# Rescheduled software pipeline: early second-hidden-layer matmuls, a split matmul/Gelu step, and explicit activation-table preload instructions

A Trainium2 kernel in raw Bass, reviewed for correctness before it was run.

## The reference

~~~python
import numpy as np
import jax
import jax.numpy as jnp
def _softmax(x, axis=-1):
    return jax.nn.softmax(x, axis=axis)
def _gelu(x):
    return jax.nn.gelu(x, approximate=True)
def _silu(x):
    return jax.nn.silu(x)
def _sigmoid(x):
    return jax.nn.sigmoid(x)
def _layernorm(x, axis=-1, eps=1e-05):
    m = jnp.mean(x, axis=axis, keepdims=True)
    v = jnp.var(x, axis=axis, keepdims=True)
    return (x - m) / jnp.sqrt(v + eps)
def _scatter_add(tgt, idx, src, axis=0):
    return tgt.at[idx].add(src)
def _segment_sum(src, seg, n):
    return jax.ops.segment_sum(src, seg, n)
kernel_name = 'mk_seq_postln_d1_jaxref_r4_1cc643'
def setup_inputs(seed: int=0):
    np.random.seed(seed)
    _w = jnp.asarray
    def _L0_attn_setup():
        import jax, jax.numpy as jnp
        import numpy as np
        B, T, C = (4, 512, 256)
        H = 16
        D = C // H
        key = jax.random.key(seed)
        k1, k2, k3, k4, k5 = jax.random.split(key, 5)
        s = 0.02
        return {'x': jax.random.normal(k1, (B, T, C), dtype=jnp.float32), 'Wqkv': jax.random.normal(k2, (C, 3 * C), dtype=jnp.float32) * s, 'bqkv': jnp.zeros((3 * C,), dtype=jnp.float32), 'Wout': jax.random.normal(k3, (C, C), dtype=jnp.float32) * s, 'bout': jnp.zeros((C,), dtype=jnp.float32)}
    _L0_attn_in = _L0_attn_setup()
    def _L0_ffn_setup():
        import jax, jax.numpy as jnp
        import numpy as np
        D_IN, D_HID = (256, 1024)
        def _ternary(key, shape):
            return jax.random.randint(key, shape, -1, 2).astype(jnp.float32)
        def _tlin(x, w, s):
            return jnp.einsum('bsi,oi->bso', x, w) * s
        key = jax.random.key(seed)
        ks = jax.random.split(key, 12)
        inv = lambda fan: 1.0 / np.sqrt(fan).astype(np.float32)
        return {'x': jax.random.normal(ks[0], (4, 512, D_IN), dtype=jnp.float32), 'w1_w': _ternary(ks[1], (D_HID, D_IN)), 'w1_s': jax.random.uniform(ks[2], (D_HID,), dtype=jnp.float32) * inv(D_IN), 'w2_w': _ternary(ks[3], (D_HID, D_IN)), 'w2_s': jax.random.uniform(ks[4], (D_HID,), dtype=jnp.float32) * inv(D_IN), 'h1_w': _ternary(ks[5], (D_HID, D_HID)), 'h1_s': jax.random.uniform(ks[6], (D_HID,), dtype=jnp.float32) * inv(D_HID), 'h2_w': _ternary(ks[7], (D_HID, D_HID)), 'h2_s': jax.random.uniform(ks[8], (D_HID,), dtype=jnp.float32) * inv(D_HID), 'w3_w': _ternary(ks[9], (D_IN, D_HID)), 'w3_s': jax.random.uniform(ks[10], (D_IN,), dtype=jnp.float32) * inv(D_HID)}
    _L0_ffn_in = _L0_ffn_setup()
    _d = {'L0_attn_x': _L0_attn_in['x'], 'L0_attn_Wqkv': _L0_attn_in['Wqkv'], 'L0_attn_bqkv': _L0_attn_in['bqkv'], 'L0_attn_Wout': _L0_attn_in['Wout'], 'L0_attn_bout': _L0_attn_in['bout'], 'L0_ffn_w1_w': _L0_ffn_in['w1_w'], 'L0_ffn_w1_s': _L0_ffn_in['w1_s'], 'L0_ffn_w2_w': _L0_ffn_in['w2_w'], 'L0_ffn_w2_s': _L0_ffn_in['w2_s'], 'L0_ffn_h1_w': _L0_ffn_in['h1_w'], 'L0_ffn_h1_s': _L0_ffn_in['h1_s'], 'L0_ffn_h2_w': _L0_ffn_in['h2_w'], 'L0_ffn_h2_s': _L0_ffn_in['h2_s'], 'L0_ffn_w3_w': _L0_ffn_in['w3_w'], 'L0_ffn_w3_s': _L0_ffn_in['w3_s']}
    _x0 = _d['L0_attn_x']
    _d['L0_attn_x'] = jax.random.normal(jax.random.fold_in(jax.random.key(seed), 1), (16, 512, 256), dtype=_x0.dtype)
    del _x0
    return _d
def reference(L0_attn_x, L0_attn_Wqkv, L0_attn_bqkv, L0_attn_Wout, L0_attn_bout, L0_ffn_w1_w, L0_ffn_w1_s, L0_ffn_w2_w, L0_ffn_w2_s, L0_ffn_h1_w, L0_ffn_h1_s, L0_ffn_h2_w, L0_ffn_h2_s, L0_ffn_w3_w, L0_ffn_w3_s):
    def _L0_attn_ref(x, Wqkv, bqkv, Wout, bout):
        import jax, jax.numpy as jnp
        import numpy as np
        B, T, C = (4, 512, 256)
        H = 16
        D = C // H
        b, t, c = x.shape
        scale = D ** (-0.5)
        qkv = x @ Wqkv + bqkv
        qkv = qkv.reshape(b, t, 3, H, D)
        q = qkv[:, :, 0].transpose(0, 2, 1, 3)
        k = qkv[:, :, 1].transpose(0, 2, 1, 3)
        v = qkv[:, :, 2].transpose(0, 2, 1, 3)
        att = jnp.einsum('bhqd,bhkd->bhqk', q, k) * scale
        causal = jnp.tril(jnp.ones((t, t), dtype=bool))
        att = jnp.where(causal, att, -jnp.inf)
        att = jax.nn.softmax(att, axis=-1)
        y = jnp.einsum('bhqk,bhkd->bhqd', att, v)
        y = y.transpose(0, 2, 1, 3).reshape(b, t, c)
        return y @ Wout + bout
    def _L0_ffn_ref(x, w1_w, w1_s, w2_w, w2_s, h1_w, h1_s, h2_w, h2_s, w3_w, w3_s):
        import jax, jax.numpy as jnp
        import numpy as np
        D_IN, D_HID = (256, 1024)
        def _ternary(key, shape):
            return jax.random.randint(key, shape, -1, 2).astype(jnp.float32)
        def _tlin(x, w, s):
            return jnp.einsum('bsi,oi->bso', x, w) * s
        h = jax.nn.silu(_tlin(x, w1_w, w1_s)) * _tlin(x, w2_w, w2_s)
        h = jax.nn.gelu(_tlin(h, h1_w, h1_s), approximate=False)
        h = jax.nn.gelu(_tlin(h, h2_w, h2_s), approximate=False)
        return _tlin(h, w3_w, w3_s)
    x = L0_attn_x
    x = _layernorm(x + _L0_attn_ref(x, L0_attn_Wqkv, L0_attn_bqkv, L0_attn_Wout, L0_attn_bout), axis=-1)
    x = _layernorm(x + _L0_ffn_ref(x, L0_ffn_w1_w, L0_ffn_w1_s, L0_ffn_w2_w, L0_ffn_w2_s, L0_ffn_h1_w, L0_ffn_h1_s, L0_ffn_h2_w, L0_ffn_h2_s, L0_ffn_w3_w, L0_ffn_w3_s), axis=-1)
    return x
_drawn_inputs = setup_inputs
def setup_inputs(seed=0):
    import zlib
    import numpy as np
    out = dict(_drawn_inputs(seed))
    spreads = {'L0_attn_bqkv': (0.0, 0.1), 'L0_attn_bout': (0.0, 0.1)}
    factors = {'L0_attn_Wqkv': 4.786,
     'L0_ffn_w1_w': 8.0,
     'L0_ffn_w1_s': 8.0,
     'L0_ffn_w2_w': 8.0,
     'L0_ffn_w2_s': 8.0,
     'L0_ffn_h1_w': 8.0,
     'L0_ffn_h1_s': 8.0,
     'L0_ffn_h2_w': 8.0,
     'L0_ffn_h2_s': 8.0,
     'L0_ffn_w3_w': 8.0,
     'L0_ffn_w3_s': 8.0}
    for name, (base, spread) in spreads.items():
        noise = np.random.default_rng([zlib.crc32(name.encode()), seed]).standard_normal(out[name].shape)
        drawn = base * np.exp(spread * noise) if base else spread * noise
        out[name] = jnp.asarray(drawn.astype(out[name].dtype))
    for name, factor in factors.items():
        out[name] = (out[name] * factor).astype(out[name].dtype)
    return out
~~~

## The kernel before

This version passed the check below.

Parts that the change does not touch are left out, as marked.

~~~python
from contextlib import ExitStack
import numpy as np
import concourse.bass as bass
from concourse import mybir
F32 = mybir.dt.float32
F32R = mybir.dt.float32r
BF16 = mybir.dt.bfloat16
I32 = mybir.dt.int32
ACT = mybir.ActivationFunctionType
ALU = mybir.AluOpType
AX_X = mybir.AxisListType.X
P = 128
B, T, C = 16, 512, 256
H = 16
D = C // H
HID = 1024
SCALE = float(D) ** -0.5
EPS = 1e-5
NEG = -3.0e38
LOW_CHUNK = 2048
LOW_BITS = 0xFFF
CB = C // P
KB = HID // P
TB = T // P
HALF = T // 2
G = 4
NG = H // G
PAIRS = G // 2
PARTS = 4
SROWS = PARTS * D
NM_ROWS = 32 + G
VW = D + 1
NP_BUF = 4
MISC = 3
def plan_iteration():
    steps = []
    def add(kind, off, *args):
        steps.append((kind, off, args))
    def exps(g, between):
        e = 0
        for kt in range(TB):
            for p in range(PAIRS):
                add("exp", 0, g, kt, p)
                steps.extend(between.get(e, []))
                e += 1
            if kt:
                add("pv", 0, g, kt - 1)
    def last_pv(g):
        add("pv", 0, g, TB - 1)
        add("o_out", 0, g)
        add("stack", 0 if g + 2 < NG else 1, (g + 2) % NG)
    def hidden(layer, off, half, after):
        for j in range(KB):
            add(layer, off, half, j)
            if "pv" in after.get(j, []):
                last_pv(after[j][1])
                steps.extend(after[j][2:])
            else:
                steps.extend(after.get(j, []))
            add("h_rest", off, layer, half, j)
    def maxes(off, g):
        return [("max", off, (g, t, p)) for t in reversed(range(TB)) for p in range(PAIRS)]
    def gated(off, half, at, others):
        between = {e: list(more) for e, more in others.items()}
        for e, n in at:
            between.setdefault(e, []).append(("gu", off, (half, n)))
            if n:
                between[e].append(("ffn_hi", off, (half, n - 1)))
        return between
    m = maxes(0, 1)
    add("y", -1, 0)
    exps(0, {0: [("y", -1, (1,))], 2: [("ln1_stats", -1, ())], 3: [("qk", 0, (3,))], 4: [m[0]], 5: [m[1]], 6: [m[2]]})
    hidden("h2", -2, 1, {0: ["pv", 0, m[3]], 1: [m[4]], 2: [m[5]], 3: [m[6], m[7]], 4: [("neg_max", 0, (1,))]})
    add("ffn_out", -2, 1)
    add("ln1", -1)
    add("ln2_stats", -2, 1)
    add("load_xT", 1)
    m = maxes(0, 2)
    steps.append(m[0])
    exps(1, gated(-1, 0, [(3, 0), (4, 1), (4, 2), (5, 3), (5, 4), (6, 5), (7, 6), (7, 7)],
                  {0: [m[1]], 1: [("x1_turn", -1, (0,))], 2: [("x1_turn", -1, (1,)), ("ln2", -2, (1,))]}))
    add("load_x", 0)
    steps.append(m[2])
    add("ffn_hi", -1, 0, KB - 1)
    last_pv(1)
    hidden("h1", -1, 0, {0: [m[3]], 1: [m[4]], 2: [m[5]], 3: [m[6], m[7]], 4: [("neg_max", 0, (2,))]})
    m = maxes(0, 3)
    add("qk", 1, 0)
    exps(2, {e + 2: [m[e]] for e in range(4)})
    hidden("h2", -1, 0, {0: ["pv", 2, m[4]], 1: [m[5]], 2: [m[6], m[7]], 3: [("neg_max", 0, (3,)), ("qk", 1, (1,))]})
    add("ffn_out", -1, 0)
    add("ln2_stats", -1, 0)
    m = maxes(1, 0)
    add("gu", -1, 1, 0)
    exps(3, gated(-1, 1, [(1, 1), (2, 2), (3, 3), (4, 4), (5, 5), (6, 6), (7, 7)], {3: [("ln2", -1, (0,))]}))
    steps.append(m[0])
    add("ffn_hi", -1, 1, KB - 1)
    last_pv(3)
    add("qk", 1, 2)
    hidden("h1", -1, 1, {0: [m[1], ("v", 1, (0,)), ("den", 0, ())], 1: [m[2], ("v", 1, (1,))],
                         2: [m[3], ("v", 1, (2,)), ("rec_save", 0, ())], 3: [m[4], ("v", 1, (3,)), ("rec_load", 0, ())],
                         4: [m[5], m[6], m[7]], 5: [("neg_max", 1, (0,))], 7: [("den_turn", 0, ())]})
    return steps
STEPS = plan_iteration()
BANKED = [s for s in STEPS if s[0] in
          ("qk", "v", "gu", "h1", "h2", "ffn_out", "y", "x1_turn", "neg_max")]
def ring_banks():
    at, banks = 0, {}
    for kind, off, args in STEPS:
        n = 2 if kind == "den_turn" else 1 if (kind, off, args) in BANKED else 0
        for m in range(n):
            key = (kind, off, args + (m,)) if kind == "den_turn" else (kind, off, args)
            banks[key] = at % MISC
            at += 1
    return banks
BANKS = ring_banks()
def steps_of(i):
    return [s for s in STEPS if i is None or 0 <= i + s[1] < B]
def over(nc, base, name, shape, dt):
    return nc.alloc_sbuf_tensor_at(name, shape, dt, offset=base)
def build(nc, x, xT, w_qk, w_v, w_out, w_ffn, cols_in, b_out, s3, out):
    with ExitStack() as ctx:
        def sb(name, shape, dt=F32):
            return ctx.enter_context(nc.sbuf_tensor(name, shape, dt))
        def psum(name, shape):
            return ctx.enter_context(nc.psum_tensor(name, shape, F32))
        def sem(name):
            return ctx.enter_context(nc.semaphore(name))
        def dram(name, shape):
            return nc.dram_tensor(name, shape, F32, kind="Internal").ap()
        W1 = sb("W1", [P, CB, HID], F32R)
        W2 = sb("W2", [P, CB, HID], F32R)
        H1 = sb("H1", [P, KB, HID], F32R)
        H2 = sb("H2", [P, KB, HID], F32R)
        W3 = sb("W3", [P, KB, C], F32R)
        FFN = (W1, W2, H1, H2, W3)
# ... lines 137 to 144 left out
        low_at = nc.sbuf_base
        Xhi = sb("Xhi", [P, KB, HALF], F32R)
        low = over(nc, low_at, "low_bits", [P, LOW_CHUNK], I32)
        Xlo = sb("Xlo", [P, KB, HALF], F32R)
        Yhi = sb("Yhi", [P, KB, HALF], F32R)
        Ylo = sb("Ylo", [P, KB, HALF], F32R)
        x1Thi = sb("x1Thi", [P, CB, T], F32R)
        x1Tlo = sb("x1Tlo", [P, CB, T], F32R)
        full_g = sb("full_g", [P, 2, HALF])
        full_h = sb("full_h", [P, 2, HALF])
        xr = sb("xr", [P, TB, C])
        x1 = sb("x1", [P, TB, C])
        z = sb("z", [P, 2, C])
        probs = sb("probs", [P, NP_BUF, 2, T])
        c_at = nc.sbuf_base
        c_hi = sb("c_hi", [P, T], F32R)
        th = over(nc, c_at, "th", [P, 2, HALF], F32)
        c_lo = sb("c_lo", [P, T], F32R)
        xTs = sb("xTs", [P, CB, T])
        nm = sb("nm", [NM_ROWS, T], F32R)
        mask = sb("mask", [P, T], BF16)
        ident = sb("ident", [P, P])
        sel = sb("sel", [H, CB, P])
        b_tot = sb("b_tot", [P, C])
        s3b = sb("s3b", [P, C])
        cols = sb("cols", [P, 40])
        bqk_c, bv_c = cols[:, 0:NG], cols[:, 4:6]
        s1_c, s2_c, sh1_c, sh2_c = (cols[:, 8 * n:8 * n + 8] for n in (1, 2, 3, 4))
        mx = sb("mx", [P, TB, G])
        dn = sb("dn", [P, H * T // P])
        st1, mv1, rs1 = sb("st1", [P, TB, 6]), sb("mv1", [P, TB, 2]), sb("rs1", [P, TB])
        st2, mv2, rs2 = sb("st2", [P, 2, 6]), sb("mv2", [P, 2, 2]), sb("rs2", [P, 2])
        minus_half = sb("minus_half", [P, TB])
        lowmax = sb("lowmax", [P, 1])
        ones_c = sb("ones_c", [P, 1])
        flag = sb("flag", [1, 1], I32)
        pS = psum("pS", [P, 2, T])
        pM = psum("pM", [P, 2, T])
        pO = psum("pO", [P, T])
        ring = psum("ring", [P, MISC, T])
        raw = [dram(f"raw{n}", w.shape) for n, w in enumerate(w_ffn)]
        qk_d = dram("qk_d", [NG, P, PARTS, T])
        den_d = dram("den_d", [H, T])
        rec_d = dram("rec_d", [H, T])
        xT_in, x_in, params_in, raw_in, weights_in = map(sem, ("xT_in", "x_in", "params_in", "raw_in", "weights_in"))
        const_rows, osb_set = sem("const_rows"), sem("osb_set")
        qk_saved, nm_in, o_moved = map(sem, ("qk_saved", "nm_in", "o_moved"))
        stack_in = [sem("stack_in0"), sem("stack_in1")]
        den_in, rec_saved, rec_in, stored = map(sem, ("den_in", "rec_saved", "rec_in", "stored"))
        qk_ready, v_ready, e_ready, m_ready, pv_done = map(sem, ("qk_ready", "v_ready", "e_ready", "m_ready", "pv_done"))
        nt_ready, xt_ready, gu_ready, h_ready = map(sem, ("nt_ready", "xt_ready", "gu_ready", "h_ready"))
        f_ready, y_ready, r_ready = map(sem, ("f_ready", "y_ready", "r_ready"))
        qk_hi, exp_done, tanh_done, x_hi, h_full = map(sem, ("qk_hi", "exp_done", "tanh_done", "x_hi", "h_full"))
        o_out, nm_hi_done, x1_hi, v_copied = map(sem, ("o_out", "nm_hi_done", "x1_hi", "v_copied"))
        qk_lo, m_done, nm_lo_done, gated, ffn_full, h_lo = map(sem, ("qk_lo", "m_done", "nm_lo_done", "gated", "ffn_full", "h_lo"))
        x1_lo, rc_done, o_norm, ln1, ln2 = map(sem, ("x1_lo", "rc_done", "o_norm", "ln1", "ln2"))
        mask_done, x_lo, xr_ready, ln1_pow, ln2_pow = map(sem, ("mask_done", "x_lo", "xr_ready", "ln1_pow", "ln2_pow"))
        consts, setup_v, setup_t, passed = map(sem, ("consts", "setup_v", "setup_t", "passed"))
        LN1, LN2 = 7, 12
        N_PARAMS = 6
        SAVES = 16 * 5
        N_CONSTS = 9
        def need(eng, s, n):
            if not (isinstance(n, int) and n <= 0):
                eng.wait_ge(s, n)
        def held(eng):
            eng.sem_inc(passed, 1)
        def pipeline(eng, body):
            for i in (-1, 0, 1, 2):
# ... lines 214 to 220 left out
        HEADS = NG * TB * G
        def u_of(kind, half, j):
            return (2 * half + (kind == "h2")) * KB + j
        def e_cols(kt):
            return T - kt * P
# ... lines 226 to 229 left out
        def _(sp):
# ... lines 231 to 239 left out
            sp.dma_start(s3b[:], s3.rearrange("(a n) -> a n", a=1).broadcast_to([P, C])).then_inc(params_in, 16)
            def move(i, steps):
                for kind, off, a in steps:
                    b = i + off
                    if kind == "load_xT" and not (isinstance(b, int) and b == 0):
                        sp.wait_ge(qk_ready, b * NG)
                        held(sp)
                        sp.dma_start(xTs[:], xT[bass.ds(b, 1)].rearrange("a (c p) t -> p (a c) t", p=P)).then_inc(xT_in, 16)
                    elif kind == "load_x":
                        if isinstance(b, int) and b == 0:
                            sp.wait_ge(raw_in, 16 * len(FFN))
                            for w, r in zip(FFN, raw):
                                sp.dma_start(w[:].bitcast(F32), r.rearrange("(k p) n -> p k n", p=P)).then_inc(weights_in, 16)
                        need(sp, ln1, b * LN1)
                        held(sp)
                        sp.dma_start(xr[:], x[bass.ds(b, 1)].rearrange("a (t p) c -> p (a t) c", p=P)).then_inc(x_in, 16)
                    elif kind == "qk":
                        g, = a
                        sp.wait_ge(qk_lo, b * NG + g + 1)
                        for part, src, rows in ((0, c_hi, slice(0, P)), (1, c_hi, slice(0, G * D)), (1, c_lo, slice(G * D, P)),
                                                (2, c_lo, slice(0, G * D)), (2, c_hi, slice(G * D, P))):
                            sp.dma_start(qk_d[g, rows, part], src[rows].bitcast(F32)).then_inc(qk_saved, 16)
                    elif kind == "stack":
                        g, = a
# ... lines 264 to 269 left out
                        held(sp)
                        for dst, qk in ((Qs, 0), (Ks, 1)):
                            rows = qk_d[g, qk * G * D:(qk + 1) * G * D].rearrange("(p s d) r n -> (s d r) p n", p=PAIRS, s=2)
                            sp.dma_start(dst[:, slot].bitcast(F32), rows).then_inc(stack_in[slot], 16)
                    elif kind == "neg_max":
                        g, = a
                        sp.wait_ge(nm_lo_done, b * NG + g + 1)
# ... lines 277 to 280 left out
                    elif kind == "o_out":
# ... lines 282 to 290 left out
                        sp.dma_start(den_d[g * G:(g + 1) * G], Osb[D:P:32, :]).then_inc(o_moved, 16)
                    elif kind == "den":
                        sp.wait_ge(o_moved, (b + 1) * (NG * 80))
                        sp.dma_start(dn[:], den_d.rearrange("h (c n) -> (h c) n", n=H * T // P)).then_inc(den_in, 16)
                    elif kind == "rec_save":
                        sp.wait_ge(rc_done, b + 1)
                        sp.dma_start(rec_d.rearrange("h (c n) -> (h c) n", n=H * T // P), dn[:]).then_inc(rec_saved, 16)
                    elif kind == "rec_load":
                        sp.wait_ge(rec_saved, (b + 1) * 16)
                        sp.dma_start(Osb[0:H], rec_d).then_inc(rec_in, 16)
                    elif kind == "ln2":
                        half, = a
                        sp.wait_ge(ln2, b * LN2 + 6 * half + 6)
                        held(sp)
                        sp.dma_start(out[bass.ds(b, 1)].rearrange("a (t p) c -> p (a t) c", p=P)[:, 2 * half:2 * half + 2],
# ... lines 306 to 314 left out
        def _(pool):
            nc.gpsimd.memset(ident[:], 0.0).then_inc(consts, 1)
            nc.gpsimd.memset(mask[:], 0.0).then_inc(consts, 1)
            nc.gpsimd.memset(sel[:], 1.0).then_inc(consts, 1)
            nc.gpsimd.memset(minus_half[:], -0.5).then_inc(consts, 1)
            nc.gpsimd.memset(ones_c[:], 1.0).then_inc(consts, 1)
            nc.gpsimd.memset(Vo[:], 1.0).then_inc(consts, 1)
            pool.wait_ge(consts, 6)
            nc.gpsimd.affine_select(out=ident[:], in_=ident[:], compare_op=ALU.not_equal, fill=1.0, base=0,
                                    pattern=[[-1, P]], channel_multiplier=1).then_inc(consts, 1)
            tri = mask[:, T - P:T]
            nc.gpsimd.affine_select(out=tri, in_=tri, compare_op=ALU.is_ge, fill=NEG, base=0,
                                    pattern=[[-1, P]], channel_multiplier=1).then_inc(consts, 1)
            heads = sel[:].rearrange("h c (e d) -> h (c e) d", d=D)
            nc.gpsimd.affine_select(out=heads, in_=heads, compare_op=ALU.is_equal, fill=0.0, base=0,
                                    pattern=[[-1, H], [0, D]], channel_multiplier=1).then_inc(consts, 1)
            def work(i, steps):
                for kind, off, a in steps:
                    b = i + off
                    if kind == "exp":
                        g, kt, p = a
                        e = e_of(g, kt, p)
                        pool.wait_ge(exp_done, b * HEADS + 2 * e + 2)
                        held(pool)
                        tri_p = probs[:, e % NP_BUF, :, 0:P]
                        nc.gpsimd.affine_select(out=tri_p, in_=tri_p, compare_op=ALU.is_ge, fill=0.0, base=0,
                                                pattern=[[0, 2], [1, P]], channel_multiplier=-1).then_inc(mask_done, 1)
                    elif kind == "ffn_hi":
                        half, j = a
                        pool.wait_ge(x_hi, b * (2 * KB) + half * KB + j + 1)
                        nc.gpsimd.tensor_tensor(Xlo[:, j], full_g[:, j % 2], Xhi[:, j].bitcast(F32),
                                                ALU.subtract).then_inc(x_lo, 1)
                    elif kind == "load_x":
                        if isinstance(b, int) and b == 0:
                            pool.wait_ge(setup_v, 4)
                        pool.wait_ge(x_in, (b + 1) * 16)
                        for t in range(TB):
                            add_b = nc.gpsimd.tensor_tensor(xr[:, t], xr[:, t], b_tot[:], ALU.add)
                        add_b.then_inc(xr_ready, 1)
                    elif kind == "ln1_stats":
                        pool.wait_ge(ln1, b * LN1 + 6)
                        nc.gpsimd.tensor_tensor(rs1[:], rs1[:], minus_half[:], ALU.pow).then_inc(ln1_pow, 1)
                    elif kind == "ln2":
                        half, = a
                        pool.wait_ge(ln2, b * LN2 + 6 * half + 5)
                        nc.gpsimd.tensor_tensor(rs2[:], rs2[:], minus_half[:, 0:2], ALU.pow).then_inc(ln2_pow, 1)
            pipeline(pool, work)
        @block.scalar
        def _(act):
            act.wait_ge(params_in, 16 * N_PARAMS)
            for w, r in zip(w_ffn, raw):
                act.dma_start(r, w).then_inc(raw_in, 16)
            def work(i, steps):
                for kind, off, a in steps:
                    b = i + off
                    if kind == "exp":
                        g, kt, p = a
                        e, n = e_of(g, kt, p), e_cols(kt)
                        need(act, pv_done, b * (NG * TB) + g * TB + kt - 1)
                        for s in range(2):
                            act.wait_ge(e_ready, b * HEADS + 2 * e + s + 1)
                            nc.scalar.activation(probs[:, e % NP_BUF, s, 0:n], pS[:, s, 0:n], ACT.Exp,
                                                 scale=SCALE).then_inc(exp_done, 1)
                    elif kind == "neg_max":
                        g, = a
                        act.wait_ge(nt_ready, b * NG + g + 1)
                        need(act, nm_in, (b * NG + g) * 64)
                        nc.scalar.activation(nm[:], ring[0:NM_ROWS, BANKS[kind, off, a]], ACT.Identity,
                                             scale=-1.0).then_inc(nm_hi_done, 1)
                    elif kind == "qk":
                        g, = a
                        act.wait_ge(qk_ready, b * NG + g + 1)
                        need(act, qk_saved, (b * NG + g) * SAVES)
                        need(act, ffn_full, (b - 2) * (2 * KB) + KB if g < 2 else (b - 1) * (2 * KB))
                        nc.scalar.activation(c_hi[:], ring[:, BANKS[kind, off, a]], ACT.Identity,
                                             bias=bqk_c[:, g:g + 1]).then_inc(qk_hi, 1)
                    elif kind == "v":
                        kt, = a
                        act.wait_ge(v_ready, b * TB + kt + 1)
                        need(act, pv_done, b * (NG * TB))
                        if isinstance(b, int) and b == 0:
                            act.wait_ge(consts, N_CONSTS)
                        nc.scalar.activation(
                            Vo[:, kt, :, 0:D], ring[:, BANKS[kind, off, a], 0:C].rearrange("p (h d) -> p h d", d=D),
                            ACT.Copy).then_inc(v_copied, 1)
                    elif kind == "o_out":
                        g, = a
                        act.wait_ge(pv_done, b * (NG * TB) + (g + 1) * TB)
                        need(act, o_moved, (b * NG + g) * 80)
                        if g == 0:
                            need(act, r_ready, b * CB)
                        nc.scalar.activation(Osb[:], pO[:], ACT.Copy).then_inc(o_out, 1)
                    elif kind == "x1_turn":
                        c, = a
                        act.wait_ge(xt_ready, b * CB + c + 1)
                        need(act, gu_ready, b * (2 * KB))
                        nc.scalar.activation(x1Thi[:, c], ring[:, BANKS[kind, off, a]], ACT.Copy).then_inc(x1_hi, 1)
                    elif kind == "gu":
                        half, j = a
                        n = half * KB + j
                        act.wait_ge(gu_ready, b * (2 * KB) + n + 1)
                        need(act, ffn_full, b * (2 * KB) + n - 1)
                        if j == 0:
                            groups = (b + 2) * NG + 2 * half
                            act.wait_ge(qk_saved, (min(groups, B * NG) if isinstance(b, int) else groups) * SAVES)
                        nc.scalar.activation(th[:, j % 2], ring[:, BANKS[kind, off, a], 0:HALF], ACT.Tanh,
                                             scale=s1_c[:, j:j + 1]).then_inc(tanh_done, 1)
                    elif kind == "ffn_hi":
                        half, j = a
                        act.wait_ge(ffn_full, b * (2 * KB) + half * KB + j + 1)
                        need(act, f_ready, b * 2 + half)
                        nc.scalar.activation(Xhi[:, j], full_g[:, j % 2], ACT.Copy).then_inc(x_hi, 1)
                    elif kind in ("h1", "h2"):
                        half, j = a
                        u = u_of(kind, half, j)
                        act.wait_ge(h_ready, b * 32 + u + 1)
                        need(act, h_lo, b * 32 + u - 1)
                        src = ring[:, BANKS[kind, off, a], 0:HALF]
                        if kind == "h1":
                            hi, sc = Yhi[:, j], sh1_c[:, j:j + 1]
                        else:
                            hi, sc = Xhi[:, j], sh2_c[:, j:j + 1]
                        nc.scalar.activation(hi, src, ACT.Gelu, scale=sc)
                        nc.scalar.activation(full_h[:, u % 2], src, ACT.Gelu, scale=sc).then_inc(h_full, 1)
            pipeline(act, work)
        @block.vector
        def _(dve):
            nc.vector.memset(Osb[0:G * D], 0.0).then_inc(osb_set, 1)
            nc.vector.memset(Osb[G * D:P], 1.0).then_inc(osb_set, 1)
            nc.vector.memset(pO[:], 0.0)
            nc.vector.memset(ring[:], 0.0).then_inc(setup_v, 1)
            dve.wait_ge(params_in, 16 * N_PARAMS)
            dve.wait_ge(consts, N_CONSTS)
            nc.vector.tensor_scalar(s1_c, s1_c, 0.5, None, ALU.mult).then_inc(setup_v, 1)
            for c in range(CB):
                spread = nc.vector.tensor_scalar(full_g[:, c, 0:P], ident[:], 0.0, bv_c[:, c:c + 1], ALU.mult, ALU.add)
            spread.then_inc(setup_v, 1)
            dve.wait_ge(setup_v, 3)
            nc.vector.tensor_tensor(s2_c, s2_c, s1_c, ALU.mult)
            dve.wait_ge(setup_t, 1)
            nc.vector.tensor_tensor(b_tot[:], pM[:, 0, 0:C], b_tot[:], ALU.add).then_inc(setup_v, 1)
            def weight_bits():
                nc.vector.memset(low[:], 0).then_inc(setup_v, 1)
                dve.wait_ge(setup_v, 5)
                dve.wait_ge(weights_in, 16 * len(FFN))
                done = 5
                for w in FFN:
                    words = w[:].bitcast(I32).rearrange("p k n -> p (k n)")
                    for at in range(0, words.shape[1], LOW_CHUNK):
                        nc.vector.scalar_tensor_tensor(out=low[:], in0=words[:, at:at + LOW_CHUNK], scalar=LOW_BITS,
                                                       in1=low[:], op0=ALU.bitwise_and,
# ... lines 466 to 470 left out
                nc.vector.tensor_copy(flag[:], pM[0:1, 0, 0:1]).then_inc(setup_v, 1)
            def work(i, steps):
                for kind, off, a in steps:
                    b = i + off
                    if kind == "max":
# ... lines 476 to 479 left out
                        for s in range(2):
                            dve.wait_ge(m_ready, nth + s + 1)
                            held(dve)
                            nc.vector.tensor_tensor_reduce(
                                pM[:, s, 0:n], pM[:, s, 0:n], mask[:, T - n:T], 1.0, NEG, ALU.add, ALU.max,
                                mx[:, t, 2 * p + s:2 * p + s + 1]).then_inc(m_done, 1)
                    elif kind == "neg_max":
                        g, = a
                        dve.wait_ge(nm_hi_done, b * NG + g + 1)
                        nc.vector.scalar_tensor_tensor(
                            out=nm[32:NM_ROWS], in0=ring[32:NM_ROWS, BANKS[kind, off, a]], scalar=-1.0,
                            in1=nm[32:NM_ROWS].bitcast(F32),
                            op0=ALU.mult, op1=ALU.subtract).then_inc(nm_lo_done, 1)
                    elif kind == "qk":
                        g, = a
                        dve.wait_ge(qk_hi, b * NG + g + 1)
                        nc.vector.scalar_tensor_tensor(
                            out=c_lo[:], in0=ring[:, BANKS[kind, off, a]], scalar=bqk_c[:, g:g + 1],
                            in1=c_hi[:].bitcast(F32), op0=ALU.add, op1=ALU.subtract).then_inc(qk_lo, 1)
                    elif kind == "x1_turn":
                        c, = a
                        dve.wait_ge(x1_hi, b * CB + c + 1)
                        nc.vector.tensor_tensor(x1Tlo[:, c], ring[:, BANKS[kind, off, a]], x1Thi[:, c].bitcast(F32),
                                                ALU.subtract).then_inc(x1_lo, 1)
                    elif kind == "gu":
                        half, j = a
                        n = b * (2 * KB) + half * KB + j
                        gate, up = (ring[:, BANKS[kind, off, a], m * HALF:(m + 1) * HALF] for m in range(2))
                        dve.wait_ge(tanh_done, n + 1)
                        nc.vector.scalar_tensor_tensor(out=th[:, j % 2], in0=th[:, j % 2], scalar=1.0, in1=up,
                                                       op0=ALU.add, op1=ALU.mult).then_inc(gated, 1)
                        dve.wait_ge(gated, n + 1)
                        need(dve, x_lo, n - 1)
                        nc.vector.scalar_tensor_tensor(out=full_g[:, j % 2], in0=gate,
                                                       scalar=s2_c[:, j:j + 1], in1=th[:, j % 2],
                                                       op0=ALU.mult, op1=ALU.mult).then_inc(ffn_full, 1)
                    elif kind == "h_rest":
                        layer, half, j = a
                        u = u_of(layer, half, j)
                        dve.wait_ge(h_full, b * 32 + u + 1)
                        hi, lo = (Yhi[:, j], Ylo[:, j]) if layer == "h1" else (Xhi[:, j], Xlo[:, j])
                        nc.vector.tensor_tensor(lo, full_h[:, u % 2], hi.bitcast(F32), ALU.subtract).then_inc(h_lo, 1)
                    elif kind == "rec_save":
                        dve.wait_ge(den_in, (b + 1) * 16)
                        need(dve, rec_saved, b * 16)
                        nc.vector.reciprocal(dn[:], dn[:]).then_inc(rc_done, 1)
                    elif kind == "den_turn":
                        for m in range(CB):
                            dve.wait_ge(r_ready, b * CB + m + 1)
                            nc.vector.tensor_tensor(Oc[:, m], Oc[:, m], ring[:, BANKS[kind, off, (m,)]],
                                                    ALU.mult).then_inc(o_norm, 1)
                    elif kind == "y":
# ... lines 532 to 534 left out
                        dve.wait_ge(xr_ready, b + 1)
                        nc.vector.tensor_tensor(rows, ring[:, BANKS[kind, off, a]].rearrange("p (t c) -> p t c", c=C),
                                                rows, ALU.add).then_inc(ln1, 1)
                        dve.wait_ge(ln1, b * LN1 + 2 * half + 1)
                        for t in (2 * half, 2 * half + 1):
                            st = nc.vector.bn_stats(st1[:, t], xr[:, t])
                        st.then_inc(ln1, 1)
                    elif kind == "ln1_stats":
                        dve.wait_ge(ln1, b * LN1 + 4)
                        held(dve)
                        for t in range(TB):
                            mv = nc.vector.bn_aggr(mv1[:, t], st1[:, t])
                        mv.then_inc(ln1, 1)
                        dve.wait_ge(ln1, b * LN1 + 5)
                        nc.vector.tensor_scalar(rs1[:], mv1[:, :, 1], EPS, None, ALU.add).then_inc(ln1, 1)
                    elif kind == "ln1":
                        dve.wait_ge(ln1_pow, b + 1)
                        need(dve, xt_ready, b * CB)
                        need(dve, ln2, (b - 1) * LN2 + 8)
                        for t in range(TB):
                            row = nc.vector.tensor_scalar(x1[:, t], xr[:, t], mv1[:, t, 0:1], rs1[:, t:t + 1],
                                                          ALU.subtract, ALU.mult)
                        row.then_inc(ln1, 1)
                    elif kind == "ffn_out":
                        half, = a
# ... lines 560 to 562 left out
                        for t in range(2):
                            scaled = nc.vector.tensor_tensor(z[:, t], ring[:, BANKS[kind, off, a], t * C:(t + 1) * C],
                                                             s3b[:], ALU.mult)
                        scaled.then_inc(ln2, 1)
                        dve.wait_ge(ln2, at + 1)
                        nc.vector.tensor_tensor(z[:], z[:], x1[:, 2 * half:2 * half + 2], ALU.add).then_inc(ln2, 1)
                    elif kind == "ln2_stats":
                        half, = a
                        at = b * LN2 + 6 * half
                        dve.wait_ge(ln2, at + 2)
                        for t in range(2):
                            st = nc.vector.bn_stats(st2[:, t], z[:, t])
                        st.then_inc(ln2, 1)
                        dve.wait_ge(ln2, at + 3)
                        held(dve)
                        for t in range(2):
                            mv = nc.vector.bn_aggr(mv2[:, t], st2[:, t])
                        mv.then_inc(ln2, 1)
                        dve.wait_ge(ln2, at + 4)
                        nc.vector.tensor_scalar(rs2[:], mv2[:, :, 1], EPS, None, ALU.add).then_inc(ln2, 1)
                    elif kind == "ln2":
                        half, = a
                        dve.wait_ge(ln2_pow, b * 2 + half + 1)
                        for t in range(2):
                            row = nc.vector.tensor_scalar(z[:, t], z[:, t], mv2[:, t, 0:1], rs2[:, t:t + 1],
                                                          ALU.subtract, ALU.mult)
                        row.then_inc(ln2, 1)
            for i in (-1, 0, 1, 2):
                work(i, steps_of(i))
# ... lines 592 to 598 left out
        def _(pe):
            RELEASE = {
                "qk": lambda g: (qk_lo, NG, g + 1),
                "v": lambda kt: (v_copied, TB, kt + 1),
                "gu": lambda half, j: (ffn_full, 2 * KB, half * KB + j + 1),
                "h1": lambda half, j: (h_full, 32, u_of("h1", half, j) + 1),
                "h2": lambda half, j: (h_full, 32, u_of("h2", half, j) + 1),
                "ffn_out": lambda half: (ln2, LN2, 6 * half + 1),
                "y": lambda half: (ln1, LN1, 2 * half + 1),
                "x1_turn": lambda c: (x1_lo, CB, c + 1),
                "neg_max": lambda g: (nm_lo_done, NG, g + 1),
                "den_turn": lambda m: (o_norm, CB, m + 1),
            }
            def iteration(i, steps, taken, general):
                def bank(kind, off, a):
                    n = BANKS[kind, off, a]
# ... lines 615 to 619 left out
                    return ring[:, n]
                def parts(w, act):
                    return (w.bitcast(F32), act.bitcast(F32)) if general else (w, act)
                for kind, off, a in steps:
# ... lines 624 to 698 left out
                    elif kind == "x1_turn":
                        c, = a
                        pe.wait_ge(ln1, (b + 1) * LN1)
                        to = bank(kind, off, a)
                        for t in range(TB):
# ... lines 704 to 763 left out
            pe.wait_ge(setup_v, 5 + chunks + 1)
            nc.tensor.matmul(pM[0:1, 0, 0:1], lowmax[:], ones_c[:], start=True, stop=True).then_inc(setup_t, 1)
            pe.wait_ge(setup_v, 5 + chunks + 2)
            has_low_bits = pe.value_load(flag[0:1, 0:1], min_val=0, max_val=1 << 20)
# ... lines 768 to 771 left out
def kernel(**inputs):
# ... lines 773 to 797 left out
    args = {n: nc.dram_tensor(f"in_{n}", v.shape, F32, kind="ExternalInput").ap() for n, v in arrays.items()}
    out = nc.dram_tensor("out_0", (B, T, C), F32, kind="ExternalOutput").ap()
# ... lines 800 to 804 left out
~~~

## The change

The change regroups the Scalar engine's work so that Exp/Tanh and Gelu phases alternate in long runs, with a one-element activation ahead of each phase to bring its table in early. The hidden-layer step is split into a TensorE part (`h1`/`h2`) and a ScalarE part (`h_act`), so the first two `h2` matmul groups can run inside the attention exponentials while their Gelus wait for the Gelu phase. Maxima, layer-norm statistics, QK projections and the last `pv` of each head group are moved to fill the gaps. The arithmetic stays the same.

~~~diff
--- before.py
+++ after.py
@@ -48,17 +48,21 @@
     def last_pv(g):
         add("pv", 0, g, TB - 1)
         add("o_out", 0, g)
         add("stack", 0 if g + 2 < NG else 1, (g + 2) % NG)
-    def hidden(layer, off, half, after):
+    def hidden(layer, off, half, g, early, after):
         for j in range(KB):
-            add(layer, off, half, j)
-            if "pv" in after.get(j, []):
-                last_pv(after[j][1])
-                steps.extend(after[j][2:])
-            else:
+            if j >= early:
+                add(layer, off, half, j)
+            if j == early:
+                last_pv(g)
+                for k in range(early):
+                    add("h_act", off, layer, half, k)
+                    add("h_rest", off, layer, half, k)
+            if j >= early:
+                add("h_act", off, layer, half, j)
                 steps.extend(after.get(j, []))
-            add("h_rest", off, layer, half, j)
+                add("h_rest", off, layer, half, j)
     def maxes(off, g):
         return [("max", off, (g, t, p)) for t in reversed(range(TB)) for p in range(PAIRS)]
     def gated(off, half, at, others):
         between = {e: list(more) for e, more in others.items()}
@@ -67,40 +71,48 @@
             if n:
                 between[e].append(("ffn_hi", off, (half, n - 1)))
         return between
     m = maxes(0, 1)
+    add("table", 0, "Exp")
     add("y", -1, 0)
-    exps(0, {0: [("y", -1, (1,))], 2: [("ln1_stats", -1, ())], 3: [("qk", 0, (3,))], 4: [m[0]], 5: [m[1]], 6: [m[2]]})
-    hidden("h2", -2, 1, {0: ["pv", 0, m[3]], 1: [m[4]], 2: [m[5]], 3: [m[6], m[7]], 4: [("neg_max", 0, (1,))]})
+    exps(0, {0: [("y", -1, (1,))], 1: [("qk", 0, (3,))], 2: [("ln1_stats", -1, ()), m[0]], 3: [("h2", -2, (1, 0))],
+             4: [m[1]], 5: [("h2", -2, (1, 1))], 6: [m[2]]})
+    add("table", 0, "Gelu")
+    hidden("h2", -2, 1, 0, 2, {2: [m[3]], 3: [m[4]], 4: [m[5]], 5: [m[6], m[7]], 6: [("neg_max", 0, (1,))]})
+    add("table", 0, "Exp")
     add("ffn_out", -2, 1)
-    add("ln1", -1)
-    add("ln2_stats", -2, 1)
-    add("load_xT", 1)
     m = maxes(0, 2)
     steps.append(m[0])
-    exps(1, gated(-1, 0, [(3, 0), (4, 1), (4, 2), (5, 3), (5, 4), (6, 5), (7, 6), (7, 7)],
-                  {0: [m[1]], 1: [("x1_turn", -1, (0,))], 2: [("x1_turn", -1, (1,)), ("ln2", -2, (1,))]}))
+    add("ln1", -1)
+    add("load_xT", 1)
+    exps(1, gated(-1, 0, [(3, 0), (4, 1), (4, 2), (5, 3), (5, 4), (6, 5), (6, 6), (7, 7)],
+                  {1: [("x1_turn", -1, (0,))], 2: [m[1], ("x1_turn", -1, (1,))], 5: [("ln2_stats", -2, (1,))]}))
     add("load_x", 0)
+    add("table", 0, "Gelu")
     steps.append(m[2])
     add("ffn_hi", -1, 0, KB - 1)
-    last_pv(1)
-    hidden("h1", -1, 0, {0: [m[3]], 1: [m[4]], 2: [m[5]], 3: [m[6], m[7]], 4: [("neg_max", 0, (2,))]})
+    add("ln2", -2, 1)
+    hidden("h1", -1, 0, 1, 0, {0: [m[3]], 1: [m[4]], 2: [m[5]], 3: [m[6], m[7]], 4: [("neg_max", 0, (2,))]})
     m = maxes(0, 3)
+    add("table", 0, "Exp")
     add("qk", 1, 0)
-    exps(2, {e + 2: [m[e]] for e in range(4)})
-    hidden("h2", -1, 0, {0: ["pv", 2, m[4]], 1: [m[5]], 2: [m[6], m[7]], 3: [("neg_max", 0, (3,)), ("qk", 1, (1,))]})
+    exps(2, {0: [("h2", -1, (0, 0))], 1: [m[0]], 2: [m[1]], 3: [("h2", -1, (0, 1))], 4: [m[2]], 6: [m[3]]})
+    add("table", 0, "Gelu")
+    hidden("h2", -1, 0, 2, 2, {2: [m[4]], 3: [m[5]], 4: [m[6], m[7]], 5: [("neg_max", 0, (3,))], 6: [("qk", 1, (1,))]})
+    add("table", 0, "Exp")
     add("ffn_out", -1, 0)
-    add("ln2_stats", -1, 0)
     m = maxes(1, 0)
     add("gu", -1, 1, 0)
-    exps(3, gated(-1, 1, [(1, 1), (2, 2), (3, 3), (4, 4), (5, 5), (6, 6), (7, 7)], {3: [("ln2", -1, (0,))]}))
-    steps.append(m[0])
+    exps(3, gated(-1, 1, [(0, 1), (2, 2), (3, 3), (4, 4), (5, 5), (6, 6), (6, 7)],
+                  {1: [m[0]], 2: [("ln2_stats", -1, (0,))], 5: [("ln2", -1, (0,))]}))
+    add("table", 0, "Gelu")
+    steps.append(m[1])
     add("ffn_hi", -1, 1, KB - 1)
-    last_pv(3)
     add("qk", 1, 2)
-    hidden("h1", -1, 1, {0: [m[1], ("v", 1, (0,)), ("den", 0, ())], 1: [m[2], ("v", 1, (1,))],
-                         2: [m[3], ("v", 1, (2,)), ("rec_save", 0, ())], 3: [m[4], ("v", 1, (3,)), ("rec_load", 0, ())],
-                         4: [m[5], m[6], m[7]], 5: [("neg_max", 1, (0,))], 7: [("den_turn", 0, ())]})
+    hidden("h1", -1, 1, 3, 0, {0: [m[2], ("v", 1, (0,)), ("den", 0, ())], 1: [m[3], ("v", 1, (1,))],
+                               2: [m[4], ("v", 1, (2,)), ("rec_save", 0, ())],
+                               3: [m[5], ("v", 1, (3,)), ("rec_load", 0, ())],
+                               4: [m[6], m[7]], 5: [("neg_max", 1, (0,))], 6: [("den_turn", 0, ())]})
     return steps
 STEPS = plan_iteration()
 BANKED = [s for s in STEPS if s[0] in
           ("qk", "v", "gu", "h1", "h2", "ffn_out", "y", "x1_turn", "neg_max")]
@@ -176,8 +188,9 @@
         st2, mv2, rs2 = sb("st2", [P, 2, 6]), sb("mv2", [P, 2, 2]), sb("rs2", [P, 2])
         minus_half = sb("minus_half", [P, TB])
         lowmax = sb("lowmax", [P, 1])
         ones_c = sb("ones_c", [P, 1])
+        loaded = sb("loaded", [1, 1])
         flag = sb("flag", [1, 1], I32)
         pS = psum("pS", [P, 2, T])
         pM = psum("pM", [P, 2, T])
         pO = psum("pO", [P, T])
@@ -360,8 +373,9 @@
                         nc.gpsimd.tensor_tensor(rs2[:], rs2[:], minus_half[:, 0:2], ALU.pow).then_inc(ln2_pow, 1)
             pipeline(pool, work)
         @block.scalar
         def _(act):
+            act.wait_ge(consts, 5)
             act.wait_ge(params_in, 16 * N_PARAMS)
             for w, r in zip(w_ffn, raw):
                 act.dma_start(r, w).then_inc(raw_in, 16)
             def work(i, steps):
@@ -423,14 +437,16 @@
                         half, j = a
                         act.wait_ge(ffn_full, b * (2 * KB) + half * KB + j + 1)
                         need(act, f_ready, b * 2 + half)
                         nc.scalar.activation(Xhi[:, j], full_g[:, j % 2], ACT.Copy).then_inc(x_hi, 1)
-                    elif kind in ("h1", "h2"):
-                        half, j = a
+                    elif kind == "table":
+                        nc.scalar.activation(loaded[:], ones_c[0:1], ACT.Exp if a[0] == "Exp" else ACT.Gelu)
+                    elif kind == "h_act":
+                        kind, half, j = a
                         u = u_of(kind, half, j)
                         act.wait_ge(h_ready, b * 32 + u + 1)
                         need(act, h_lo, b * 32 + u - 1)
-                        src = ring[:, BANKS[kind, off, a], 0:HALF]
+                        src = ring[:, BANKS[kind, off, (half, j)], 0:HALF]
                         if kind == "h1":
                             hi, sc = Yhi[:, j], sh1_c[:, j:j + 1]
                         else:
                             hi, sc = Xhi[:, j], sh2_c[:, j:j + 1]
~~~

## The check

The check is the build for the chip, then a run in the instruction-level simulator with its race detector on. The run must end, and the outputs must be finite and agree with the reference within bounds. The ways it can end:

A. it passes
B. a data race: two accesses to the same memory (SBUF, PSUM or DRAM) that nothing orders, a PSUM bank conflict among them
C. a semaphore race: a wait that different increments can meet, or an increment or clear that is not ordered with a wait and can change what the wait sees
D. deadlock or hang: instructions wait on each other for ever, whether the build finds the cycle, the simulator stops, or the run times out
E. NaN or inf turns up in an output or on the way
F. wrong values: finite, but they differ from the reference by more than the check allows
G. a read of memory that was never written or still holds another tile's data, or an access out of bounds
H. the build refuses the kernel: no space, an operand or instruction that the hardware rules do not allow, or a check of the builder such as low-precision accumulation
I. the chip stops the program with an error

## The review, before the run

**Ring banks (highest structural risk).** One iteration takes 68 slots (4 qk, 4 v, 16 gu, 16 h1, 16 h2, 2 ffn_out, 2 y, 2 x1_turn, 4 neg_max, 2 den_turn), the same as before.
- In group 0 the order is y0, y1, qk3, h2(0), h2(1), h2(2). No banked step falls between the early groups, so they hold exactly the three banks.
- h2(0), h2(1) and h2(2) need the releases of y0, y1 and qk3. All three come from DVE steps placed at or before e=1.
- h2(3) waits for `h_full` of h2(0). ACT issues that after `o_out(0)`, which within this trip needs only `pv(0,3)`, and TensorE places that before h2(3). There is no cycle.
- In group 2, h2(0..2) follow h1(6), h1(7) and qk(1,0), all released earlier.
- `den_turn`, now at j=6, follows h1(5) and neg_max(1,0). h1(7) follows h1(6). Both are safe.

**`h_act` indexing.** `BANKS[kind, off, (half, j)]` matches the keys made from `("h2", -2, (1, 0))`. Rebinding `kind` happens after the branch is chosen. `u` stays monotone, so `h_ready`, `h_full` and `h_lo` count in order.

**`full_h` reuse.** `need(act, h_lo, b * 32 + u - 1)` makes h_act(2) wait for h_rest(0). DVE runs h_rest(0) and h_rest(1) before the next max, so this closes.

**Xhi/Xlo/Yhi/Ylo.** An early h2 only reads Y. X is written in `h_act`/`h_rest` after `h_ready`, which follows every h1 matmul on TensorE. The next `ffn_hi` waits for `f_ready`. Safe.

**`th` over `c_hi`.** qk3 now sits at e=1, and gu half 0 waits for `(b+2)*NG` saved groups, which covers it. qk(1,1) at j=6 still precedes gu half 1, whose count is two groups higher. The reverse direction is held by `ffn_full`. Safe.

**Maxima.** Each group's m[0..7] appear once, in order, before their `neg_max`. The next group's m[0] comes after it, so `mx` is not overwritten early. Each m[0] also follows the `stack` that loads its slot.

**Layer norm.** `ln2` still counts stats (3, 4, 5) and row (6) per half in order. Pool's `ln2` now follows `load_x` and `ffn_hi` 7, neither of which depends on a later DVE step. `ln1` still follows `ffn_out(-2,1)`, as `(b-1)*LN2+8` requires.

**Attention buffers.** Every `last_pv(g)` still precedes `exps(g+1)`, so the `pv_done` and `o_out` waits can be met. `v` still follows `pv(3,3)`. The chain den, rec_save, rec_load, den_turn keeps its order.

**Warm-up and tail.** `table` has offset 0, so it vanishes at i=-1 and i≥16. It only preloads. At i=17 only h2, ffn_out and ln2 work remains, and it drains.

**Table instruction.** `ones_c` is the fifth Pool memset, covered by `act.wait_ge(consts, 5)`. The shapes are [1,1] on both sides. `loaded` costs a few bytes per partition. Summing the visible tiles with a guess at the omitted ones comes close to the roughly 208 KiB that the Trainium skill's SBUF page gives as usable, so space is tight but probably sufficient.

**Least trust: `loaded`.** Every `table` step writes it with no semaphore. In steady state, `h_lo` or `pv_done` waits order successive writes. After the first three Gelu preloads of i=0 (and once at i=1) h1/h2 are absent, so from a Gelu preload to the next Exp preload ACT runs only `o_out`, `neg_max` and sometimes `qk`. In these gaps none of their waits depends on the preload, so only ScalarE's program order separates the two writes. ScalarE is strict FIFO, and the passing version already relies on in-order completion (`hi` is covered by the next instruction's `h_full`). Nothing reads `loaded`. A detector that demands a semaphore for same-engine write-after-write would object, and the own-engine wait on `ln2` in `ln1` hints at caution there.

**Numerics.** Same operations on the same operands.

Chances: A 67%, B 19%, C 2%, D 5%, E 1%, F 2%, G 1%, H 3%, I 0%.

Forecast: A.

## The result

The version failed with a data race.

~~~text
RaceCondition: Single-core race (core 0)
WRITE(loaded) without proper synchronization with prior op WRITE(loaded) which is Activation instruction #32, but this WRITE is only synchronized with Activation instructions through #31.
Prior Instruction I-1656 : ACT Activation out=[dt.float32@loaded_set:[[1, 1], [1, 1]]] in=[dt.float32@ones_c_set:[[1, 1], [1, 1]], 0, 1, 0] func=ActivationFunctionType.Gelu 
Current Instruction I-1662 : ACT Activation out=[dt.float32@loaded_set:[[1, 1], [1, 1]]] in=[dt.float32@ones_c_set:[[1, 1], [1, 1]], 0, 1, 0] func=ActivationFunctionType.Exp 
~~~

## The repair

A later version passed the same check. Against the failing version:

~~~diff
--- before.py
+++ after.py
@@ -66,51 +66,51 @@
         return [("max", off, (g, t, p)) for t in reversed(range(TB)) for p in range(PAIRS)]
     def gated(off, half, at, others):
         between = {e: list(more) for e, more in others.items()}
         for e, n in at:
             between.setdefault(e, []).append(("gu", off, (half, n)))
             if n:
                 between[e].append(("ffn_hi", off, (half, n - 1)))
         return between
     m = maxes(0, 1)
-    add("table", 0, "Exp")
+    add("table", 0, "Exp", 0)
     add("y", -1, 0)
     exps(0, {0: [("y", -1, (1,))], 1: [("qk", 0, (3,))], 2: [("ln1_stats", -1, ()), m[0]], 3: [("h2", -2, (1, 0))],
              4: [m[1]], 5: [("h2", -2, (1, 1))], 6: [m[2]]})
-    add("table", 0, "Gelu")
+    add("table", 0, "Gelu", 1)
     hidden("h2", -2, 1, 0, 2, {2: [m[3]], 3: [m[4]], 4: [m[5]], 5: [m[6], m[7]], 6: [("neg_max", 0, (1,))]})
-    add("table", 0, "Exp")
+    add("table", 0, "Exp", 2)
     add("ffn_out", -2, 1)
     m = maxes(0, 2)
     steps.append(m[0])
     add("ln1", -1)
     add("load_xT", 1)
     exps(1, gated(-1, 0, [(3, 0), (4, 1), (4, 2), (5, 3), (5, 4), (6, 5), (6, 6), (7, 7)],
                   {1: [("x1_turn", -1, (0,))], 2: [m[1], ("x1_turn", -1, (1,))], 5: [("ln2_stats", -2, (1,))]}))
     add("load_x", 0)
-    add("table", 0, "Gelu")
+    add("table", 0, "Gelu", 3)
     steps.append(m[2])
     add("ffn_hi", -1, 0, KB - 1)
     add("ln2", -2, 1)
     hidden("h1", -1, 0, 1, 0, {0: [m[3]], 1: [m[4]], 2: [m[5]], 3: [m[6], m[7]], 4: [("neg_max", 0, (2,))]})
     m = maxes(0, 3)
-    add("table", 0, "Exp")
+    add("table", 0, "Exp", 4)
     add("qk", 1, 0)
     exps(2, {0: [("h2", -1, (0, 0))], 1: [m[0]], 2: [m[1]], 3: [("h2", -1, (0, 1))], 4: [m[2]], 6: [m[3]]})
-    add("table", 0, "Gelu")
+    add("table", 0, "Gelu", 5)
     hidden("h2", -1, 0, 2, 2, {2: [m[4]], 3: [m[5]], 4: [m[6], m[7]], 5: [("neg_max", 0, (3,))], 6: [("qk", 1, (1,))]})
-    add("table", 0, "Exp")
+    add("table", 0, "Exp", 6)
     add("ffn_out", -1, 0)
     m = maxes(1, 0)
     add("gu", -1, 1, 0)
     exps(3, gated(-1, 1, [(0, 1), (2, 2), (3, 3), (4, 4), (5, 5), (6, 6), (6, 7)],
                   {1: [m[0]], 2: [("ln2_stats", -1, (0,))], 5: [("ln2", -1, (0,))]}))
-    add("table", 0, "Gelu")
+    add("table", 0, "Gelu", 7)
     steps.append(m[1])
     add("ffn_hi", -1, 1, KB - 1)
     add("qk", 1, 2)
     hidden("h1", -1, 1, 3, 0, {0: [m[2], ("v", 1, (0,)), ("den", 0, ())], 1: [m[3], ("v", 1, (1,))],
                                2: [m[4], ("v", 1, (2,)), ("rec_save", 0, ())],
                                3: [m[5], ("v", 1, (3,)), ("rec_load", 0, ())],
                                4: [m[6], m[7]], 5: [("neg_max", 1, (0,))], 6: [("den_turn", 0, ())]})
     return steps
 STEPS = plan_iteration()
@@ -207,19 +207,21 @@
         qk_ready, v_ready, e_ready, m_ready, pv_done = map(sem, ("qk_ready", "v_ready", "e_ready", "m_ready", "pv_done"))
         nt_ready, xt_ready, gu_ready, h_ready = map(sem, ("nt_ready", "xt_ready", "gu_ready", "h_ready"))
         f_ready, y_ready, r_ready = map(sem, ("f_ready", "y_ready", "r_ready"))
         qk_hi, exp_done, tanh_done, x_hi, h_full = map(sem, ("qk_hi", "exp_done", "tanh_done", "x_hi", "h_full"))
         o_out, nm_hi_done, x1_hi, v_copied = map(sem, ("o_out", "nm_hi_done", "x1_hi", "v_copied"))
         qk_lo, m_done, nm_lo_done, gated, ffn_full, h_lo = map(sem, ("qk_lo", "m_done", "nm_lo_done", "gated", "ffn_full", "h_lo"))
         x1_lo, rc_done, o_norm, ln1, ln2 = map(sem, ("x1_lo", "rc_done", "o_norm", "ln1", "ln2"))
         mask_done, x_lo, xr_ready, ln1_pow, ln2_pow = map(sem, ("mask_done", "x_lo", "xr_ready", "ln1_pow", "ln2_pow"))
         consts, setup_v, setup_t, passed = map(sem, ("consts", "setup_v", "setup_t", "passed"))
+        tables = sem("tables")
         LN1, LN2 = 7, 12
+        TABLES = sum(kind == "table" for kind, _, _ in STEPS)
         N_PARAMS = 6
         SAVES = 16 * 5
         N_CONSTS = 9
         def need(eng, s, n):
             if not (isinstance(n, int) and n <= 0):
                 eng.wait_ge(s, n)
         def held(eng):
             eng.sem_inc(passed, 1)
         def pipeline(eng, body):
@@ -433,19 +435,22 @@
                             act.wait_ge(qk_saved, (min(groups, B * NG) if isinstance(b, int) else groups) * SAVES)
                         nc.scalar.activation(th[:, j % 2], ring[:, BANKS[kind, off, a], 0:HALF], ACT.Tanh,
                                              scale=s1_c[:, j:j + 1]).then_inc(tanh_done, 1)
                     elif kind == "ffn_hi":
                         half, j = a
                         act.wait_ge(ffn_full, b * (2 * KB) + half * KB + j + 1)
                         need(act, f_ready, b * 2 + half)
                         nc.scalar.activation(Xhi[:, j], full_g[:, j % 2], ACT.Copy).then_inc(x_hi, 1)
                     elif kind == "table":
-                        nc.scalar.activation(loaded[:], ones_c[0:1], ACT.Exp if a[0] == "Exp" else ACT.Gelu)
+                        name, n = a
+                        need(act, tables, b * TABLES + n)
+                        nc.scalar.activation(loaded[:], ones_c[0:1],
+                                             ACT.Exp if name == "Exp" else ACT.Gelu).then_inc(tables, 1)
                     elif kind == "h_act":
                         kind, half, j = a
                         u = u_of(kind, half, j)
                         act.wait_ge(h_ready, b * 32 + u + 1)
                         need(act, h_lo, b * 32 + u - 1)
                         src = ring[:, BANKS[kind, off, (half, j)], 0:HALF]
                         if kind == "h1":
                             hi, sc = Yhi[:, j], sh1_c[:, j:j + 1]
                         else:
~~~

## Which parts matter

Each of these was run through the same check:

- only the part of the repair at lines 216 to 442 (from `LN1, LN2 = 7, 12`) of the failing version: was refused by the build ("ValueError: not enough values to unpack (expected 2, got 1) /   line 377, in build: @block.scalar /   line 460, in _: pipeline(act, work)")
- the repair without its part at lines 75 to 75 (from `add("table", 0, "Exp")`) of the failing version: was refused by the build ("ValueError: not enough values to unpack (expected 2, got 1) /   line 377, in build: @block.scalar /   line 460, in _: pipeline(act, work)")
- the repair without its part at lines 79 to 81 (from `add("table", 0, "Gelu")`) of the failing version: was refused by the build ("ValueError: not enough values to unpack (expected 2, got 1) /   line 377, in build: @block.scalar /   line 460, in _: pipeline(act, work)")
- the repair without its part at lines 90 to 90 (from `add("table", 0, "Gelu")`) of the failing version: was refused by the build ("ValueError: not enough values to unpack (expected 2, got 1) /   line 377, in build: @block.scalar /   line 460, in _: pipeline(act, work)")
- the repair without its part at lines 96 to 101 (from `add("table", 0, "Exp")`) of the failing version: was refused by the build ("ValueError: not enough values to unpack (expected 2, got 1) /   line 377, in build: @block.scalar /   line 460, in _: pipeline(act, work)")
- the repair without its part at lines 107 to 107 (from `add("table", 0, "Gelu")`) of the failing version: was refused by the build ("ValueError: not enough values to unpack (expected 2, got 1) /   line 377, in build: @block.scalar /   line 460, in _: pipeline(act, work)")

## Why

**The fault.** The line is the new step `nc.scalar.activation(loaded[:], ones_c[0:1], ACT.Exp if a[0] == "Exp" else ACT.Gelu)`. All eight `table` steps of an iteration write the same one-element tile. The instruction increments nothing and waits for nothing. With no drain between them, as here, two such writes are ordered for the detector only if ScalarE, between them, waits on something that depends on the first write or on a later ScalarE activation.

**Where it breaks.** The message fits the first Gelu/Exp pair of trip i=0, if the five `act.dma_start` calls are counted with the activations:

- The DMAs are #1 to #5.
- Trip -1 has `qk` three times, `v` four times and `neg_max` once: #6 to #13.
- Trip 0 has the Exp table step (#14), four exps (#15–18), `qk` 3 (#19) and twelve exps (#20–31).
- The Gelu table step is #32.

The `h2` steps with offset -2 are absent in this trip. Only `o_out` for group 0 and `neg_max` for group 1 follow before the next Exp table step.

- `o_out` waits with `act.wait_ge(pv_done, b * (NG * TB) + (g + 1) * TB)`, that is 4. This reaches back to the last exp, #31.
- `neg_max` waits for `nt_ready` and for `nm_in` at 64. Neither wait depends on #32.

So the Exp write is "only synchronized with Activation instructions through #31", one short.

The instruction numbers fit too, if each wait takes one. After I-1656 come a wait, `o_out`, two waits and `neg_max`, and then I-1662. For the second pair of that trip the `o_moved` wait is no longer skipped, so the gap would be seven.

In steady state `need(act, h_lo, b * 32 + u - 1)` lies between a Gelu preload and the next Exp preload and depends on a later activation. The exposure comes from the first trips, where the hidden layers are missing. The Exp write #14 has no increment either, yet the message shows it as covered by "through #31". An increment of a later ScalarE activation, once waited for, covers every activation before it.

**The repair.** `.then_inc(tables, 1)` makes each preload signal its own completion. `need(act, tables, b * TABLES + n)` makes the next preload wait for all earlier ones. With eight steps per iteration, step n of iteration b has `b * 8 + n` predecessors, so the count is exact on every trip. This is a real completion order and not a silenced check.

The numbers 0 to 7 in the `add("table", ...)` lines feed `name, n = a`. The part runs show only that: each partial version stops with "not enough values to unpack (expected 2, got 1)". They do not separate the wait from the increment. Nothing else in the schedule was touched, so the moved maxima, early `h2` steps and bank order have no part in the fault.

**Not settled.** The tool names one pair. Whether other pairs in trips 0 and 1 would also be reported was not run. Giving every preload its own scratch element within an iteration, with no semaphore, was not run either.

## On a chip

Probably no harm to the result: both writes go to a scratch element that no printed line reads, and the Trainium skill's PSUM page describes ScalarE's queue as strict FIFO. This rests on that page and the code; nothing was run on a chip.

## The review in hindsight

The review named the cause exactly but chose another letter. Under "Least trust" it picked `loaded`, the Gelu-to-Exp pair at i=0, and the steps between them whose waits do not reach the preload. It even wrote that a detector demanding a semaphore for same-engine write-after-write "would object". It then gave B 19% and forecast A.

What went wrong is the inference drawn from "the passing version already relies on in-order completion (`hi` is covered by the next instruction's `h_full`)". The statement is true, but that precedent is a different case. There a later activation increments `h_full` and the consumer waits for it, so a semaphore carries the order. The second write of `loaded` follows no such wait.

The code hinted at the rule before any run. Pool waits for its own memsets with `pool.wait_ge(consts, 6)` before the in-place `affine_select`. DVE waits for its own step with `dve.wait_ge(gated, n + 1)`. In these two places an engine's program order alone is not treated as an order between two accesses, though there the second instruction reads what the first wrote. ScalarE's reused outputs `c_hi` and `nm` sit behind the waits `need(act, qk_saved, ...)` and `need(act, nm_in, ...)`. "Nothing reads `loaded`" bears on harm, not on whether two writes are ordered.

## What to carry to other kernels

When a change adds a dummy instruction that writes a shared scratch tile, treat the tile as a real buffer: name the wait or explicit drain that orders each write after the one before, even on the same engine when that is ScalarE, as here. Here the race detector did not accept ScalarE's program order alone; it counted in-order completion through an increment that had been waited for. Check the first trips of a software pipeline separately, because the steps whose waits give the order in steady state may be absent there.
